# A change to a kernel

A Trainium2 kernel in Tile for eight cores. Each change is traced through the code before it is run; then its result is given, and at the end why.

## The inputs

From the reference program:

~~~python
kernel_name = 'mk_flamingo_gated_d2_seqx_r8_33f818'
~~~

The reference program's inputs, by name, type and shape, before any split over the cores:

~~~text
x: bfloat16 [64, 64, 128]
ctx_1024: bfloat16 [64, 64, 128]
g_xattn: bfloat16 [2]
g_ffn: bfloat16 [2]
L0_xattn_Wg: bfloat16 [128, 8]
L0_xattn_bg: bfloat16 [8]
L0_xattn_W1: bfloat16 [8, 128, 512]
L0_xattn_b1: bfloat16 [8, 512]
L0_xattn_W2: bfloat16 [8, 512, 128]
L0_xattn_b2: bfloat16 [8, 128]
L0_ffn_gate_w: bfloat16 [32, 128]
L0_ffn_gate_bias: bfloat16 [32]
L0_ffn_w_gate: bfloat16 [32, 64, 128]
L0_ffn_w_up: bfloat16 [32, 64, 128]
L0_ffn_w_down: bfloat16 [32, 128, 64]
L0_ffn_sh_gate: bfloat16 [128, 128]
L0_ffn_sh_up: bfloat16 [128, 128]
L0_ffn_sh_down: bfloat16 [128, 128]
L1_xattn_W_Q: bfloat16 [128, 128]
L1_xattn_b_Q: bfloat16 [128]
L1_xattn_W_K: bfloat16 [128, 128]
L1_xattn_b_K: bfloat16 [128]
L1_xattn_W_V: bfloat16 [128, 128]
L1_xattn_b_V: bfloat16 [128]
L1_xattn_W_O: bfloat16 [128, 128]
L1_xattn_b_O: bfloat16 [128]
L1_ffn_W1: bfloat16 [512, 128]
L1_ffn_b1: bfloat16 [512]
L1_ffn_W2: bfloat16 [128, 512]
L1_ffn_b2: bfloat16 [128]
~~~

## The kernel

This version passes the check below.

~~~python
import contextlib
import concourse.bass as bass
import concourse.tile as tile
from concourse import mybir
from concourse.kernels.custom_comms.mesh import tile_mesh_allgather_device
BF = mybir.dt.bfloat16
HF = mybir.dt.float16
F32 = mybir.dt.float32
ALU = mybir.AluOpType
ACT = mybir.ActivationFunctionType
AX = mybir.AxisListType
GROUPS = [list(range(8))]
BIG = 3.0e38
NH = 2
TH = 2
HT = 256
NB = 4
class Engine:
    def __init__(self, sched, name, eng):
        self.sched, self.name, self.eng = sched, name, eng
    def __getattr__(self, method):
        def call(*args, **kw):
            self.sched.add(self.name, getattr(self.eng, method), method, args, kw)
        return call
class Schedule:
    LAT = {"PE": 200, "DVE": 110, "ACT": 120, "POOL": 90, "SP": 60}
    SELF = {"PE": 0, "DVE": 127, "ACT": 110, "POOL": 101, "SP": 0}
    def __init__(self):
        self.ops, self.hist, self.cold = [], {}, True
    @staticmethod
    def box(ap):
        p0, n = ap.start_partition(), ap.partition_size()
        it = mybir.dt.size(ap.dtype)
        row = 1
        for d in ap.tensor.shape[1:]:
            row *= d
        row *= mybir.dt.size(ap.tensor.dtype)
        lo = (ap.offset * it) % row
        hi = lo + it
        pst, pn = ap.ap[0]
        for st, k in ap.ap[1:]:
            hi += st * (k - 1) * it
        return p0, p0 + max(1, (pst * it * (pn - 1)) // row + 1), lo, hi
    def cost(self, eng, method, kw, aps):
        outs = [a for a in aps if a is not None]
        cols = max(a.free_size() for a in outs)
        if eng == "PE":
            n = kw["out"].free_size()
            return max(n * (0.83 if self.cold else 0.515), 27)
        if eng == "DVE":
            if method == "memset":
                return 10 + cols * 0.27
            if method == "reciprocal":
                return 64 + cols * 6.3
            if method == "max":
                return 70 + cols
            if method == "bn_aggr":
                return 75
            two = all(mybir.dt.size(a.dtype) == 2 and "ps" not in a.tensor.name for a in outs)
            return 64 + cols * (0.53 if two and method in ("tensor_tensor", "tensor_copy", "tensor_scalar") else 1.04)
        if eng == "ACT":
            return 97 + cols * 0.745
        if eng == "POOL":
            if method == "tensor_tensor":
                return 664 if kw.get("op") == ALU.pow else 30 + cols * 2.1
            return 60 + cols * 1.0
        return 60
    def add(self, eng, fn, method, args, kw):
        w, r = [], []
        if method == "memset":
            w.append(args[0])
        for k, v in kw.items():
            if hasattr(v, "start_partition") or hasattr(v, "tensor"):
                (w if k in ("out", "accum_out") else r).append(v)
        dma = method == "dma_start"
        acc = method == "matmul" and not kw["start"]
        op = dict(eng=eng, fn=fn, args=args, kw=kw, i=len(self.ops), pred={}, dma=0)
        if dma:
            src, dst = kw["in_"], kw["out"]
            nb = 1
            for d in dst.shape:
                nb *= d
            nb *= 2
            run = src.ap[-1][1] * 2 if src.ap[-1][0] == 1 else 2
            op["dma"] = max(60, nb / (330.0 if run >= 512 else 180.0))
            op["dur"] = 60
            r = []
        else:
            op["dur"] = self.cost(eng, method, kw, w + r)
        me = []
        for ap, wr in [(a, False) for a in r] + [(a, True) for a in w]:
            b = self.box(ap)
            if method == "matmul" and wr and kw["start"]:
                b = (b[0] // 32 * 32, -(-b[1] // 32) * 32, 0, 1 << 20)
            me.append((ap.tensor.name, b, wr, acc and wr))
        for name, b, wr, ac in me:
            for j, b2, wr2, ac2 in reversed(self.hist.get(name, [])):
                if (wr or wr2) and not (ac and ac2) and b[0] < b2[1] and b2[0] < b[1] and b[2] < b2[3] and b2[2] < b[3]:
                    op["pred"][j] = True
        for name, b, wr, ac in me:
            self.hist.setdefault(name, []).append((op["i"], b, wr, ac))
        self.ops.append(op)
    def lat(self, a, b):
        if a["dma"]:
            return 1150
        return self.SELF[a["eng"]] if a["eng"] == b["eng"] else self.LAT[a["eng"]]
    def run(self):
        ops = self.ops
        succ = [[] for _ in ops]
        for op in ops:
            for j in op["pred"]:
                succ[j].append(op["i"])
        prio = [0.0] * len(ops)
        for op in reversed(ops):
            i = op["i"]
            d = op["dur"] + op["dma"]
            prio[i] = d + max([prio[k] + self.lat(op, ops[k]) for k in succ[i]], default=0.0)
        left = [len(op["pred"]) for op in ops]
        ready = [0.0] * len(ops)
        free = {e: 0.0 for e in self.SELF}
        avail = {e: [] for e in free}
        for op in ops:
            if not left[op["i"]]:
                avail[op["eng"]].append(op["i"])
        dma_free = 0.0
        order = []
        while len(order) < len(ops):
            best = None
            for e, lst in avail.items():
                if not lst:
                    continue
                t = max(free[e], min(ready[i] for i in lst))
                c = max((i for i in lst if ready[i] <= t), key=lambda i: (ops[i]["dma"] > 0, -i if ops[i]["dma"] else prio[i], -i))
                if best is None or t < best[0]:
                    best = (t, e, c)
            t, e, i = best
            op = ops[i]
            avail[e].remove(i)
            free[e] = t + op["dur"]
            end = free[e]
            if op["dma"]:
                dma_free = max(dma_free, t + 1000) + op["dma"]
                end = dma_free
            op["t"] = t
            order.append(i)
            for k in succ[i]:
                ready[k] = max(ready[k], end + self.lat(op, ops[k]))
                left[k] -= 1
                if not left[k]:
                    avail[ops[k]["eng"]].append(k)
        for i in order:
            ops[i]["fn"](*ops[i]["args"], **ops[i]["kw"])
        return max(free.values())
def input_shard_spec():
    ax = ("core_a", "core_b", "hbm")
    return {"x": (ax, None, None), "ctx_1024": (ax, None, None)}
def kernel(tc, ins, outs):
    nc = tc.nc
    ins = {k: v[tuple(slice(None) for _ in v.shape)] for k, v in ins.items()}
    out = outs[0][:, :, :]
    with contextlib.ExitStack() as st:
        cst = st.enter_context(tc.sbuf_pool(name="cst", bufs=1))
        pp = st.enter_context(tc.psum_pool(name="pp", bufs=1))
        banks = [pp.tile([128, 512], F32, name="ps%d" % i, tag="ps%d" % i) for i in range(8)]
        turn = {}
        def bank(group, dt):
            k = turn.get(group, 0)
            turn[group] = k + 1
            b = banks[group[k % len(group)]]
            return b[:] if dt == F32 else b[:].bitcast(dt)
        def big(dt=F32):
            return bank((0, 1, 2, 3, 4), dt)
        bigt = big
        def sm(dt=F32):
            return bank((5,), dt)
        def ya():
            return bank((6, 7), F32)
        def yacc():
            return ya()[:, 0:HT].rearrange("p (t d) -> p t d", d=128)
        def c(shape, dt, name):
            return cst.tile(shape, dt, name=name, tag=name)
        works = {}
        def w(shape, dt, name, bufs=2):
            k = turn.get(name, 0)
            turn[name] = k + 1
            key = "%s_%d" % (name, k % bufs)
            if key not in works:
                works[key] = c(shape, dt, key)
            return works[key]
        sch = Schedule()
        V, S, G, PE, SP = [Engine(sch, n, e) for n, e in (("DVE", nc.vector), ("ACT", nc.scalar), ("POOL", nc.gpsimd), ("PE", nc.tensor), ("SP", nc.sync))]
        man = contextlib.ExitStack()
        man.enter_context(tc.manual_schedule(engines=None))
        ctx_s = c([128, NH, TH, 128], BF, "ctx_s")
        SP.dma_start(out=ctx_s[:], in_=ins["ctx_1024"].rearrange("b s d -> (b s) d").rearrange("(h p t) d -> p h t d", h=NH, t=TH))
        x_s = c([128, NH, TH, 128], BF, "x_s")
        SP.dma_start(out=x_s[:], in_=ins["x"].rearrange("b s d -> (b s) d").rearrange("(h p t) d -> p h t d", h=NH, t=TH))
        wg_s = c([128, 8], BF, "wg_s")
        S.dma_start(out=wg_s[:], in_=ins["L0_xattn_Wg"])
        brow = c([1, 4, 128], BF, "brow")
        S.dma_start(out=brow[0:1, 0, 0:8], in_=ins["L0_xattn_bg"].unsqueeze(0))
        w1 = c([128, 8, 512], BF, "w1")
        w1p = c([128, 8, 512], HF, "w1p")
        for g in range(4):
            SP.dma_start(out=w1[:, 2 * g:2 * g + 2, :], in_=ins["L0_xattn_W1"][2 * g:2 * g + 2].rearrange("e d f -> d e f"))
        G.dma_start(out=w1p[127:128, :, :], in_=ins["L0_xattn_b1"].unsqueeze(0))
        kx = c([128, NH * NB, 2, 2, 64], HF, "kx")
        vb = c([128, 32, 3, 2, 8], HF, "vb")
        oneb = c([128, 3, 2, 8], HF, "oneb")
        selc = c([128, 2, 2], F32, "selc")
        msc = c([128, 4], F32, "msc")
        wke = c([128, 2, 4, 2, 16], BF, "wke")
        wqe = c([128, 2, 4, 2, 16], BF, "wqe")
        bke = c([1, 2, 4, 2, 16], BF, "bke")
        bqe = c([1, 2, 4, 2, 16], BF, "bqe")
        nmx = [c([128, 2, 4, 32], HF, "nmx%d" % h) for h in range(NH)]
        onesl = c([1, 512], BF, "onesl")
        onesrow = c([1, 128], BF, "onesrow")
        def make_identity_(t):
            V.memset(t[:], 0.0)
            G.affine_select(out=t[:], in_=t[:], compare_op=ALU.not_equal, fill=1.0, base=0, pattern=[[-1, 128]], channel_multiplier=1)
        dummy = c([128, 2], F32, "dummy")
        V.memset(dummy[:], 0.0)
        warm = c([128, 512], HF, "warm")
        V.memset(warm[:].bitcast(F32), 0.0)
        V.memset(onesrow[:], 1.0)
        V.memset(onesl[:], 1.0)
        V.memset(bke[:], 0.0)
        V.memset(bqe[:], 0.0)
        S.activation(out=dummy[:, 1:2], in_=dummy[:, 0:1], func=ACT.Exp)
        ident = c([128, 128], BF, "ident")
        make_identity_(ident)
        tm = c([128, 128], BF, "tm")
        G.affine_select(out=tm[:], in_=ident[:], compare_op=ALU.not_equal, fill=-1.0, base=-127, pattern=[[0, 128]], channel_multiplier=1)
        identh = c([128, 128], HF, "identh")
        make_identity_(identh)
        mhalf = c([128, TH], F32, "mhalf")
        V.memset(mhalf[:], -0.5)
        m8b = c([128, NH * TH, 8], F32, "m8b")
        V.memset(m8b[:], BIG)
        g8b = [c([128, TH, 8], F32, "g8b%d" % h) for h in range(NH)]
        for h in range(NH):
            V.memset(g8b[h][:], BIG)
        b2r = c([128, 128], BF, "b2r")
        V.memset(b2r[:], 0.0)
        g_s = c([128, 4], BF, "g_s")
        S.dma_start(out=g_s[:, 0:2], in_=ins["g_xattn"].partition_broadcast(128))
        S.dma_start(out=g_s[:, 2:4], in_=ins["g_ffn"].partition_broadcast(128))
        w2 = c([128, 32, 128], BF, "w2")
        w2v = ins["L0_xattn_W2"].rearrange("e f d -> (e f) d").rearrange("(p c) d -> p c d", c=32)
        SP.dma_start(out=w2[:, 0:8, :], in_=w2v[:, 0:8, :])
        SP.dma_start(out=w2[:, 8:32, :], in_=w2v[:, 8:32, :])
        SP.dma_start(out=b2r[0:128:16, :], in_=ins["L0_xattn_b2"])
        gw_s = c([32, 128], BF, "gw_s")
        SP.dma_start(out=gw_s[:], in_=ins["L0_ffn_gate_w"])
        gb_s = c([128, 32], BF, "gb_s")
        SP.dma_start(out=gb_s[:], in_=ins["L0_ffn_gate_bias"].partition_broadcast(128))
        wgn = c([128, 17, 128], BF, "wgn")
        wun = c([128, 17, 128], BF, "wun")
        wdn = c([128, 2048], BF, "wdn")
        wdsn = c([128, 128], BF, "wdsn")
        SP.dma_start(out=wgn[:, 0:16, :], in_=ins["L0_ffn_w_gate"].rearrange("e i d -> (e i) d").rearrange("(p c) d -> p c d", c=16))
        SP.dma_start(out=wun[:, 0:16, :], in_=ins["L0_ffn_w_up"].rearrange("e i d -> (e i) d").rearrange("(p c) d -> p c d", c=16))
        SP.dma_start(out=wgn[:, 16, :], in_=ins["L0_ffn_sh_gate"])
        SP.dma_start(out=wun[:, 16, :], in_=ins["L0_ffn_sh_up"])
        SP.dma_start(out=wdsn[:], in_=ins["L0_ffn_sh_down"])
        f1n = c([128, 512], BF, "f1n")
        SP.dma_start(out=f1n[:], in_=ins["L1_ffn_W1"].rearrange("(p c) d -> p (c d)", c=4))
        f2n = c([128, 512], BF, "f2n")
        SP.dma_start(out=f2n[:], in_=ins["L1_ffn_W2"])
        SP.dma_start(out=wdn[:].rearrange("p (e i) -> p e i", i=64), in_=ins["L0_ffn_w_down"].rearrange("e h i -> h e i"))
        wqkvo = c([128, 4, 128], BF, "wqkvo")
        for i, n in enumerate(("W_K", "W_V", "W_Q", "W_O")):
            SP.dma_start(out=wqkvo[:, i, :], in_=ins["L1_xattn_" + n])
        cols = c([128, 8], BF, "cols")
        SP.dma_start(out=brow[0:1, 3, :], in_=ins["L1_xattn_b_V"].unsqueeze(0))
        for be, n in ((bke, "b_K"), (bqe, "b_Q")):
            for e in range(2):
                SP.dma_start(out=be[0:1, e, :, 0, :], in_=ins["L1_xattn_" + n].rearrange("(g e c) -> e g c", g=4, e=2)[e].unsqueeze(0))
        SP.dma_start(out=cols[:, 4:8], in_=ins["L1_ffn_b1"].rearrange("(p c) -> p c", c=4))
        SP.dma_start(out=brow[0:1, 1, :], in_=ins["L1_xattn_b_O"].unsqueeze(0))
        SP.dma_start(out=brow[0:1, 2, :], in_=ins["L1_ffn_b2"].unsqueeze(0))
        ev_dve = lambda o, i: V.tensor_copy(out=o, in_=i)
        ev_act = lambda o, i: S.copy(out=o, in_=i)
        NT = NH * TH
        wps = ya()
        def keep_warm(n):
            for _ in range(n):
                PE.matmul(out=wps[:], lhsT=warm[:, 0:128], rhs=warm[:], start=True, stop=True)
        stp = [c([128, TH, 9], F32, "stp%d" % i) for i in range(4)]
        for q_ in stp:
            V.memset(q_[:], 0.0)
            V.memset(q_[:, :, 8:9], 128.0 * 1e-5)
        lnk = [0]
        def ln_stats(src, pieces=False):
            stt = stp[lnk[0] % 4]
            lnk[0] += 1
            mv = w([128, TH, 2], F32, "bnmv", 3)
            rs = w([128, TH], F32, "bnrs", 3)
            for t in range(TH):
                V.bn_stats(out=stt[:, t, 0:6], in_=src[:, t, :])
            for t in range(TH):
                V.bn_aggr(out=mv[:, t, :], in_=stt[:, t, :])
            G.tensor_tensor(out=rs[:], in0=mv[:, :, 1], in1=mhalf[:], op=ALU.pow)
            return mv, rs
        def ln_norm(src, st_, one=False):
            mv, rs = st_
            xh = w([128, TH, 128], HF, "xh")
            for t in range(TH):
                V.tensor_scalar(out=xh[:, t, :], in0=src[:, t, :], scalar1=mv[:, t, 0:1], scalar2=rs[:, t:t + 1], op0=ALU.subtract, op1=ALU.mult)
            if one:
                V.memset(xh[:, :, 127:128], 1.0)
            return xh
        def tpose(srcs, get=None):
            dt = srcs[0].dtype
            idt = ident if dt == BF else identh
            p = (get or sm)(dt)
            pv = p[:].rearrange("p (n m) -> p n m", m=128)
            k, m = srcs[0].shape
            for i, s_ in enumerate(srcs):
                PE.transpose(out=pv[0:m, i, 0:k], in_=s_, identity=idt[0:k, 0:k])
            return pv[0:m, 0:len(srcs), 0:k]
        def ln_T(xh, get=None):
            return tpose([xh[:, t, :] for t in range(TH)], get)
        def ln_ev(ps, nm, ev):
            xT = w([128, TH, 128], HF, "xT" + nm)
            ev(xT[:], ps)
            return xT[:].rearrange("p t m -> p (t m)")
        ctxT = c([128, NH, TH, 128], BF, "ctxT")
        cps = tpose([ctx_s[:, h, t, :] for h in range(NH) for t in range(TH)])
        ev_act(ctxT[:].rearrange("p h t m -> p (h t) m"), cps)
        keep_warm(3)
        st1 = [ln_stats(x_s[:, h, :, :]) for h in range(NH)]
        lgp = sm()
        lgv = lgp[:, 0:NT * 8].rearrange("p (t e) -> p t e", e=8)
        for t in range(NT):
            PE.matmul(out=lgv[:, t, :], lhsT=ctxT[:, t // TH, t % TH, :], rhs=wg_s[:], start=True, stop=False)
            PE.matmul(out=lgv[:, t, :], lhsT=onesrow[:], rhs=brow[0:1, 0, 0:8], start=False, stop=True)
        xh1 = [None, None]
        xh1[0] = ln_norm(x_s[:, 0, :, :], st1[0], True)
        def fold(e):
            p = big()
            PE.matmul(out=p[:], lhsT=tm[:], rhs=w1[:, e, :], start=True, stop=True)
            ev_act(w1p[0:127, e, :], p[0:127, :])
        lg = c([128, NT, 8], F32, "lg")
        V.tensor_copy(out=lg[:], in_=lgv)
        fold(0)
        m8 = c([128, NT, 8], F32, "m8")
        for t in range(NT):
            V.max(out=m8[:, t, :], in_=lg[:, t, :])
        ex = c([128, NT, 8], F32, "ex")
        V.tensor_tensor(out=ex[:], in0=lg[:], in1=m8[:, :, 0:1].broadcast_to([128, NT, 8]), op=ALU.subtract)
        V.tensor_copy(out=m8b[:, :, 0:2], in_=m8[:, :, 0:2])
        fold(1)
        S.activation(out=ex[:], in_=ex[:], func=ACT.Exp)
        xT1 = [None, None]
        p = ln_T(xh1[0])
        xh1[1] = ln_norm(x_s[:, 1, :, :], st1[1], True)
        lgr = c([128, NT, 8], F32, "lgr")
        for t in range(NT):
            V.match_replace(out=lgr[:, t, :], in_to_replace=m8b[:, t, :], in_values=lg[:, t, :], imm_value=-BIG)
        xT1[0] = ln_ev(p, "1", ev_dve)
        fold(2)
        fold(3)
        msk = c([128, NT, 8], F32, "msk")
        V.tensor_tensor(out=msk[:], in0=lg[:], in1=lgr[:], op=ALU.not_equal)
        p = ln_T(xh1[1])
        V.tensor_tensor(out=msk[:], in0=msk[:], in1=ex[:], op=ALU.mult)
        fold(4)
        s1 = c([128, NT], F32, "s1")
        V.tensor_reduce(out=s1[:], in_=msk[:], axis=AX.X, op=ALU.add)
        V.reciprocal(out=s1[:], in_=s1[:])
        xT1[1] = ln_ev(p, "1", ev_dve)
        V.tensor_tensor(out=msk[:], in0=msk[:], in1=s1[:].unsqueeze(2).broadcast_to([128, NT, 8]), op=ALU.mult)
        c1r = c([128, NT, 8, 16], HF, "c1r")
        V.tensor_copy(out=c1r[:].rearrange("p t e r -> p (t e) r"), in_=msk[:].rearrange("p t e -> p (t e)").unsqueeze(2).broadcast_to([128, NT * 8, 16]))
        fold(5)
        fold(6)
        cb1 = c([128, NT, 128], HF, "cb1")
        p = tpose([c1r[:, t, :, :].rearrange("p e r -> p (e r)") for t in range(NT)])
        ev_dve(cb1[:], p)
        fold(7)
        keep_warm(1)
        tg = c([128, 4], F32, "tg")
        G.memset(wke[:], 0.0)
        G.memset(wqe[:], 0.0)
        for h in range(NH):
            G.memset(nmx[h][:], 0.0)
        sv_ = selc[:].rearrange("p e h -> p (e h)")
        G.tensor_tensor(out=sv_, in0=ident[:, 16:20], in1=ident[:, 52:56], op=ALU.add)
        G.tensor_tensor(out=sv_, in0=sv_, in1=ident[:, 88:92], op=ALU.add)
        G.tensor_tensor(out=sv_, in0=sv_, in1=ident[:, 124:128], op=ALU.add)
        G.memset(vb[:].rearrange("p a e h d -> p (a e h d)").bitcast(F32), 0.0)
        G.memset(oneb[:], 0.0)
        G.memset(oneb[0:64, 0:3:2, 0, :], 1.0)
        G.memset(oneb[64:128, 0:3:2, 1, :], 1.0)
        w1f = w1p[:].rearrange("p e f -> p (e f)")
        x1 = c([128, NH, TH, 128], F32, "x1")
        def moe1(h, plan):
            yv = yacc()
            cb = cb1[:, h * TH:(h + 1) * TH, :].rearrange("p t m -> p (t m)").unsqueeze(1).broadcast_to([128, 2, HT])
            pend = []
            def second():
                q, hs = pend.pop(0)
                for f in range(2):
                    for t in range(TH):
                        PE.matmul(out=yv[:, t, :], lhsT=hs[:, f, t * 128:(t + 1) * 128], rhs=w2[:, 2 * q + f, :], start=False,
                                  stop=(q == 15 and f == 1), skip_group_check=True)
            fin = []
            def finish():
                a, b = fin.pop(0)
                V.tensor_tensor(out=a[:], in0=b[:], in1=cb, op=ALU.mult)
            for q in range(16):
                hp = big()
                hv = hp[:].rearrange("p (f t) -> p f t", f=2)
                for f in range(2):
                    PE.matmul(out=hv[:, f, :], lhsT=w1f[:, 2 * q + f::32], rhs=xT1[h], start=True, stop=True)
                if q == 1:
                    for t in range(TH):
                        PE.matmul(out=yv[:, t, :], lhsT=cb1[:, h * TH + t, :], rhs=b2r[:], start=(t == 0), stop=False, skip_group_check=True)
                hs = w([128, 2, HT], HF, "hs", 7)
                old = len(fin)
                if plan[q] == "D":
                    V.scalar_tensor_tensor(out=hs[:], in0=hv, scalar=0.0, in1=cb, op0=ALU.max, op1=ALU.mult)
                else:
                    hr = w([128, 2, HT], HF, "hr", 6)
                    S.activation(out=hr[:], in_=hv, func=ACT.Relu)
                    if plan[q] == "P":
                        G.tensor_tensor(out=hs[:], in0=hr[:], in1=cb, op=ALU.mult)
                    else:
                        fin.append((hs, hr))
                yield
                if old:
                    finish()
                pend.append((q, hs))
                if len(pend) > 4:
                    second()
                yield
            while fin:
                finish()
            while len(pend) > 1:
                second()
                yield
            second()
            for t in range(TH):
                V.scalar_tensor_tensor(out=x1[:, h, t, :], in0=yv[:, t, :], scalar=tg[:, 0:1], in1=x_s[:, h, t, :], op0=ALU.mult, op1=ALU.add)
        x2 = c([128, NH, TH, 128], F32, "x2")
        gwT = c([128, 32], BF, "gwT")
        wgT = c([128, 17, 128], BF, "wgT")
        wuT = c([128, 17, 128], BF, "wuT")
        wdT = c([128, 17, 128], BF, "wdT")
        def prep2():
            S.activation(out=tg[:], in_=g_s[:], func=ACT.Tanh)
            ev_act(gwT[:].unsqueeze(1), tpose([gw_s[:]], bigt))
            yield
            k = 0
            for wn, wT, g0, g1 in ((wgn, wgT, 0, 8), (wun, wuT, 0, 8), (wgn, wgT, 8, 16), (wun, wuT, 8, 16),
                                   (wdn, wdT, 0, 8), (wdn, wdT, 8, 16), (wgn, wgT, 16, 17), (wun, wuT, 16, 17), (wdn, wdT, 16, 17)):
                if wn is wdn:
                    src = [wdsn[:]] if g0 == 16 else [wdn[:, i::16] for i in range(g0, g1)]
                else:
                    src = [wn[:, i, :] for i in range(g0, g1)]
                p = tpose(src, bigt)
                yield
                (ev_dve if k in (0, 2) else ev_act)(wT[:, g0:g1, :], p)
                k += 1
                yield
        def gate2(h, out):
            xv = x1[:, h, :, :]
            st_ = ln_stats(xv)
            yield
            yield
            yield
            yield
            xh = ln_norm(xv, st_)
            yield
            p = ln_T(xh)
            yield
            xT = ln_ev(p, "2", ev_dve)
            yield
            lp = sm()
            lv = lp[:, 0:TH * 32].rearrange("p (t e) -> p t e", e=32)
            for t in range(TH):
                PE.matmul(out=lv[:, t, :], lhsT=xT[:, t * 128:(t + 1) * 128], rhs=gwT[:], start=True, stop=True)
            out.append(xT)
            yield
            sc = w([128, TH, 32], F32, "sc")
            S.activation(out=sc[:], in_=lv, func=ACT.Tanh, scale=0.5)
            yield
            V.tensor_scalar(out=sc[:], in0=sc[:], scalar1=0.5, scalar2=0.5, op0=ALU.mult, op1=ALU.add)
            yield
            sb = w([128, TH, 32], F32, "sb")
            V.tensor_tensor(out=sb[:], in0=sc[:], in1=gb_s[:].unsqueeze(1).broadcast_to([128, TH, 32]), op=ALU.add)
            yield
            sv = sb[:].rearrange("p t (g a b) -> p (t g) a b", a=2, b=2)
            NG = TH * 8
            mx = w([128, NG, 2], F32, "mx")
            mn = w([128, NG, 2], F32, "mn")
            V.tensor_tensor(out=mx[:], in0=sv[:, :, :, 0], in1=sv[:, :, :, 1], op=ALU.max)
            yield
            V.tensor_tensor(out=mn[:], in0=sv[:, :, :, 0], in1=sv[:, :, :, 1], op=ALU.min)
            yield
            t1 = w([128, NG], F32, "t1")
            t2 = w([128, NG], F32, "t2")
            t3 = w([128, NG], F32, "t3")
            gs = w([128, TH, 8], F32, "gs")
            V.tensor_tensor(out=t1[:], in0=mx[:, :, 0], in1=mx[:, :, 1], op=ALU.max)
            yield
            V.tensor_tensor(out=t2[:], in0=mx[:, :, 0], in1=mx[:, :, 1], op=ALU.min)
            yield
            V.tensor_tensor(out=t3[:], in0=mn[:, :, 0], in1=mn[:, :, 1], op=ALU.max)
            yield
            V.tensor_tensor(out=t2[:], in0=t2[:], in1=t3[:], op=ALU.max)
            yield
            V.tensor_tensor(out=gs[:].rearrange("p t g -> p (t g)"), in0=t1[:], in1=t2[:], op=ALU.add)
            yield
            g8 = w([128, TH, 8], F32, "g8")
            gr = w([128, TH, 8], F32, "gr")
            for t in range(TH):
                V.max(out=g8[:, t, :], in_=gs[:, t, :])
                yield
            V.tensor_copy(out=g8b[h][:, :, 0:4], in_=g8[:, :, 0:4])
            yield
            for t in range(TH):
                V.match_replace(out=gr[:, t, :], in_to_replace=g8b[h][:, t, :], in_values=gs[:, t, :], imm_value=-BIG)
                yield
            V.tensor_tensor(out=gr[:], in0=gr[:], in1=gs[:], op=ALU.not_equal)
            yield
            mk = w([128, TH, 32], F32, "mk")
            V.tensor_tensor(out=mk[:].rearrange("p t (g a) -> p (t g) a", a=4), in0=sb[:].rearrange("p t (g a) -> p (t g) a", a=4),
                            in1=gr[:].rearrange("p t g -> p (t g)").unsqueeze(2).broadcast_to([128, NG, 4]), op=ALU.mult)
            yield
            e8 = w([128, TH, 8], F32, "e8")
            er = w([128, TH, 32], F32, "er")
            for t in range(TH):
                V.max(out=e8[:, t, :], in_=mk[:, t, :])
                yield
            for t in range(TH):
                V.match_replace(out=er[:, t, :], in_to_replace=e8[:, t, :], in_values=mk[:, t, :], imm_value=-BIG)
                yield
            V.tensor_tensor(out=er[:], in0=er[:], in1=mk[:], op=ALU.not_equal)
            yield
            V.tensor_tensor(out=er[:], in0=er[:], in1=sc[:], op=ALU.mult)
            yield
            s2 = w([128, TH], F32, "s2")
            V.tensor_reduce(out=s2[:], in_=er[:], axis=AX.X, op=ALU.add)
            yield
            V.tensor_scalar(out=s2[:], in0=s2[:], scalar1=1e-20, scalar2=0.4, op0=ALU.add, op1=ALU.mult)
            yield
            V.reciprocal(out=s2[:], in_=s2[:])
            yield
            V.tensor_tensor(out=er[:], in0=er[:], in1=s2[:].unsqueeze(2).broadcast_to([128, TH, 32]), op=ALU.mult)
            yield
            c2r = w([128, TH, 32, 4], HF, "c2r")
            V.tensor_copy(out=c2r[:].rearrange("p t e r -> p (t e) r"), in_=er[:].rearrange("p t e -> p (t e)").unsqueeze(2).broadcast_to([128, TH * 32, 4]))
            yield
            p = tpose([c2r[:, t, :, :].rearrange("p e r -> p (e r)") for t in range(TH)])
            yield
            yield
            cb2 = w([128, TH, 128], HF, "cb2")
            ev_dve(cb2[:], p)
            out.append(cb2[:].rearrange("p t m -> p (t m)").unsqueeze(1).broadcast_to([128, 2, HT]))
        def moe2(h, xT, cb2, plan, last=None):
            yv = yacc()
            order = [(16, 17)] + [(i, i + 2) for i in range(0, 16, 2)]
            pend = []
            fin = []
            def second():
                oi, c0, n, aw = pend.pop(0)
                for k in range(n):
                    for t in range(TH):
                        PE.matmul(out=yv[:, t, :], lhsT=aw[:, k, t * 128:(t + 1) * 128], rhs=wdT[:, c0 + k, :],
                                  start=(oi == 0 and k == 0 and t == 0), stop=(oi == 8), skip_group_check=True)
            def finish():
                a, b, d = fin.pop(0)
                V.tensor_tensor(out=a[:], in0=b[:], in1=d[:], op=ALU.mult)
            for oi, (c0, c1_) in enumerate(order):
                n = c1_ - c0
                guv = [big()[:].rearrange("p (k t) -> p k t", k=2) for _ in range(2)]
                for i, wT in enumerate((wgT, wuT)):
                    for k in range(n):
                        PE.matmul(out=guv[i][:, k, :], lhsT=wT[:, c0 + k, :], rhs=xT, start=True, stop=True)
                sg = w([128, 2, HT], HF, "sg", 6)
                S.activation(out=sg[:, 0:n, :], in_=guv[0][:, 0:n, :], func=ACT.Silu)
                if oi == 8 and last is not None:
                    last()
                aw = w([128, 2, HT], HF, "aw", 6)
                if c0 == 16:
                    yield
                    V.tensor_tensor(out=aw[:, 0:n, :], in0=guv[1][:, 0:n, :], in1=sg[:, 0:n, :], op=ALU.mult)
                    yield
                else:
                    av = w([128, 2, HT], HF, "av", 6)
                    how = plan[oi - 1]
                    if how != "D":
                        uh = w([128, 2, HT], HF, "uh", 4)
                        S.copy(out=uh[:], in_=guv[1])
                    yield
                    if len(fin) > 1:
                        finish()
                        yield
                    (G if how == "P" else V).tensor_tensor(out=av[:], in0=(guv[1] if how == "D" else uh[:]), in1=cb2, op=ALU.mult)
                    fin.append((aw, av, sg))
                    yield
                pend.append((oi, c0, n, aw))
                if len(pend) > 3:
                    second()
                yield
            while fin:
                finish()
                yield
            while len(pend) > 1:
                second()
            second()
            for t in range(TH):
                V.scalar_tensor_tensor(out=x2[:, h, t, :], in0=yv[:, t, :], scalar=tg[:, 2:3], in1=x1[:, h, t, :], op0=ALU.mult, op1=ALU.add)
        cdup = c([128, 8, 2, TH, 32], BF, "cdup")
        for h in range(NH):
            for t in range(TH):
                G.tensor_copy(out=cdup[:, h * NB:(h + 1) * NB, :, t, :],
                              in_=ctxT[:, h, t, :].rearrange("p (b j) -> p b j", j=32).unsqueeze(2).broadcast_to([128, NB, 2, 32]))
        def prep3a():
            for wt, i in ((wke, 0), (wqe, 2)):
                G.tensor_copy(out=wt[:, :, :, 0, :], in_=wqkvo[:, i, :].rearrange("p (g e c) -> p e g c", g=4, e=2))
            V.tensor_reduce(out=msc[:], in_=ident[:].rearrange("p (g x d) -> p x g d", x=4, d=8), axis=AX.XY, op=ALU.add)
        def prep3():
            cb_ = ctxT[:].rearrange("p h t (b j) -> p h b t j", b=NB)
            for e in range(2):
                kp = big()
                for h in range(NH):
                    PE.matmul(out=kp[:, h * HT:(h + 1) * HT], lhsT=wke[:, e].rearrange("p g z c -> p (g z c)"), rhs=cb_[:, h], start=(h == 0), stop=False, skip_group_check=True)
                PE.matmul(out=kp[:], lhsT=bke[0:1, e].rearrange("p g z c -> p (g z c)"), rhs=onesl[:], start=False, stop=True, skip_group_check=True)
                yield
                yield
                for i in range(2):
                    S.activation(out=kx[:, :, e, i, :], in_=kp[:].rearrange("p (b k) -> p b k", k=64), func=ACT.Identity, scale=msc[:, i:i + 1], bias=selc[:, e, i:i + 1])
                    yield
                    yield
            for b4 in range(2):
                vp = big()
                PE.matmul(out=vp[:], lhsT=onesrow[:], rhs=brow[0:1, 3, :].unsqueeze(1).broadcast_to([1, 4, 128]), start=True, stop=False, skip_group_check=True)
                for b in range(4):
                    bb = b4 * 4 + b
                    PE.matmul(out=vp[:, b * 128:(b + 1) * 128], lhsT=cdup[:, bb].rearrange("p a t j -> p (a t j)"), rhs=wqkvo[:, 1, :],
                              start=False, stop=(b == 3), skip_group_check=True)
                vv = vp[:].rearrange("p (bj e h d) -> p bj e h d", bj=16, e=2, h=2)
                yield
                for hh in range(2):
                    S.copy(out=vb[64 * hh:64 * hh + 64, b4 * 16:(b4 + 1) * 16, 0:3:2, hh, :], in_=vv[64 * hh:64 * hh + 64, :, :, hh, :])
                yield
        x3 = c([128, NH, TH, 128], F32, "x3")
        def attn_q(h, out):
            xv = x2[:, h, :, :]
            qps = ya()
            qpv = qps[:].rearrange("p (e m) -> p e m", e=2)
            for e in range(2):
                PE.matmul(out=qpv[:, e, :], lhsT=bqe[0:1, e].rearrange("p g z c -> p (g z c)"), rhs=onesl[:, 0:HT], start=(e == 0), stop=False, skip_group_check=True)
            st_ = ln_stats(xv)
            yield
            yield
            xh = ln_norm(xv, st_)
            yield
            p = ln_T(xh)
            yield
            xT = ln_ev(p, "3", ev_dve)
            yield
            xb = xT.rearrange("p (t b j) -> p b t j", t=TH, b=NB)
            for e in range(2):
                PE.matmul(out=qpv[:, e, :], lhsT=wqe[:, e].rearrange("p g z c -> p (g z c)"), rhs=xb, start=False, stop=True, skip_group_check=True)
            yield
            q0 = w([128, 2, NB, 64], HF, "q0")
            S.copy(out=q0[:, 0].rearrange("p b q -> p (b q)"), in_=qpv[:, 0])
            V.tensor_copy(out=q0[:, 1].rearrange("p b q -> p (b q)"), in_=qpv[:, 1])
            yield
            nm = w([128, 2, 4, 4], HF, "nm")
            sps = [big() for g in range(4)]
            for e in range(2):
                for b in range(NB):
                    for g in range(4):
                        PE.matmul(out=sps[g][64 * (b % 2):64 * (b % 2) + 64, (2 * (b // 2) + e) * 128:(2 * (b // 2) + e + 1) * 128],
                                  lhsT=q0[32 * g:32 * g + 32, e, b, :], rhs=kx[32 * g:32 * g + 32, h * NB + b, e].rearrange("p i k -> p (i k)"),
                                  start=True, stop=True, skip_group_check=True, tile_position=(32 * g, 64 * (b % 2)))
            yield
            for g in range(4):
                V.tensor_reduce(out=nm[:, :, g, :], in_=sps[g][:].rearrange("p (a x k) -> p a x k", a=2, k=64), axis=AX.X, op=ALU.max, negate=True)
                yield
            V.tensor_copy(out=nmx[h][:, :, :, 16:32], in_=nm[:].rearrange("p a g x -> p a (g x)").unsqueeze(2).broadcast_to([128, 2, 4, 16]))
            yield
            for e in range(2):
                for bp in range(2):
                    PE.matmul(out=qpv[:, e, bp * 128:(bp + 1) * 128], lhsT=nmx[h][:, bp].rearrange("p g x -> p (g x)"), rhs=identh[:],
                              start=False, stop=True, skip_group_check=True)
            yield
            qx = w([128, 2, NB, 64], HF, "qx")
            S.copy(out=qx[:, 0].rearrange("p b q -> p (b q)"), in_=qpv[:, 0])
            (V.tensor_copy if h == 0 else S.copy)(out=qx[:, 1].rearrange("p b q -> p (b q)"), in_=qpv[:, 1])
            out.append(qx)
            yield
        def attn_s(h, qx):
            sps = [big() for g in range(4)]
            spv = [p[:].rearrange("p (a e b q) -> p a e b q", a=2, e=2, b=2) for p in sps]
            for b in range(NB):
                for e in range(2):
                    for g in range(4):
                        PE.matmul(out=spv[g][:, b // 2, e, b % 2, :], lhsT=kx[32 * g:32 * g + 32, h * NB + b, e].rearrange("p i k -> p (i k)"),
                                  rhs=qx[32 * g:32 * g + 32, e, b, :], start=True, stop=True, skip_group_check=True, tile_position=(32 * g, 0))
            yield
            cs = ya()
            cv = cs[:].rearrange("p (s b q) -> p s b q", s=2, b=NB)
            cT = w([128, TH, NB, 32], HF, "cT")
            rc = w([128, HT], F32, "rc")
            pts = [[], []]
            for a in range(2):
                for g in range(4):
                    pT = w([128, 2, 2, 64], HF, "pT", 16)
                    S.activation(out=pT[:], in_=spv[g][:, a], func=ACT.Exp, scale=float(8.0 ** -0.5))
                    pts[a].append(pT)
            yield
            for a in range(2):
                for e in range(2):
                    for g in range(4):
                        PE.matmul(out=cs[32 * g:32 * g + 32, HT + 128 * a:HT + 128 * (a + 1)], lhsT=oneb[:, e:e + 2].rearrange("p e h d -> p (e h d)"),
                                  rhs=pts[a][g][:, e].rearrange("p b q -> p (b q)"), start=(a == 0 and e == 0), stop=(e == 1), skip_group_check=True, tile_position=(0, 32 * g))
                for b in range(2):
                    for e in range(2):
                        for g in range(4):
                            PE.matmul(out=cv[32 * g:32 * g + 32, 0, 2 * a + b, :], lhsT=vb[:, (h * NB + 2 * a + b) * 4 + g, e:e + 2].rearrange("p e h d -> p (e h d)"),
                                      rhs=pts[a][g][:, e, b, :], start=False, stop=(e == 1), skip_group_check=True, tile_position=(0, 32 * g))
                yield
            for a in range(2):
                V.reciprocal(out=rc[:, 128 * a:128 * (a + 1)], in_=cs[:, HT + 128 * a:HT + 128 * (a + 1)])
                V.tensor_tensor(out=cT[:, :, 2 * a:2 * a + 2, :].rearrange("p t b j -> p b t j"), in0=cv[:, 0, 2 * a:2 * a + 2, :].rearrange("p b (t j) -> p b t j", t=TH),
                                in1=rc[:, 128 * a:128 * (a + 1)].rearrange("p (b t j) -> p b t j", b=2, t=TH), op=ALU.mult)
                yield
            ov = sm()
            o2 = ov[:, 0:HT].rearrange("p (t d) -> p t d", t=TH)
            for t in range(TH):
                PE.matmul(out=o2[:, t, :], lhsT=onesrow[:], rhs=brow[0:1, 1, :], start=True, stop=False, skip_group_check=True)
                PE.matmul(out=o2[:, t, :], lhsT=cT[:, t].rearrange("p b j -> p (b j)"), rhs=wqkvo[:, 3, :], start=False, stop=True, skip_group_check=True)
            yield
            for t in range(TH):
                V.scalar_tensor_tensor(out=x3[:, h, t, :], in0=o2[:, t, :], scalar=tg[:, 1:2], in1=x2[:, h, t, :], op0=ALU.mult, op1=ALU.add)
            yield
        f1T = c([128, 4, 128], BF, "f1T")
        f2T = c([128, 4, 128], BF, "f2T")
        def prep4():
            ones_f = c([128, 128], F32, "ones_f")
            G.memset(ones_f[:], 1.0 / 65536.0)
            asum = c([128, 2], F32, "asum")
            for i, src in enumerate((f1n, f2n)):
                ab = w([128, 512], BF, "ab")
                S.activation(out=ab[:], in_=src[:], func=ACT.Abs, accum_out=asum[:, i:i + 1])
                yield
            scp = big()
            PE.matmul(out=scp[:, 0:2], lhsT=ones_f[:], rhs=asum[:], start=True, stop=True)
            yield
            thr = c([128, 4], F32, "thr")
            V.tensor_scalar(out=thr[:, 0:2], in0=scp[:, 0:2], scalar1=1e-8, scalar2=0.5, op0=ALU.max, op1=ALU.mult)
            V.tensor_scalar(out=thr[:, 2:4], in0=scp[:, 0:2], scalar1=1e-8, scalar2=-0.5, op0=ALU.max, op1=ALU.mult)
            fts = []
            for i, src in enumerate((f1n, f2n)):
                neg = w([128, 512], BF, "neg")
                V.tensor_scalar(out=neg[:], in0=src[:], scalar1=thr[:, 2 + i:3 + i], scalar2=None, op0=ALU.is_lt)
                ft = w([128, 512], BF, "ft")
                V.tensor_scalar(out=ft[:], in0=src[:], scalar1=thr[:, i:i + 1], scalar2=None, op0=ALU.is_gt)
                G.tensor_tensor(out=ft[:], in0=ft[:], in1=neg[:], op=ALU.subtract)
                fts.append(ft)
                yield
            yield
            yield
            for i, (ft, dst) in enumerate(((fts[0], f1T), (fts[1], f2T))):
                p = tpose([ft[:, k * 128:(k + 1) * 128] for k in range(4)] if i == 0 else [ft[:, k::4] for k in range(4)], bigt)
                yield
                ev_act(dst[:], p)
        mine = [c([128, TH, 128], BF, "mine%d" % h) for h in range(NH)]
        every = [c([128, 8, TH * 128], BF, "every%d" % h) for h in range(NH)]
        of = out.rearrange("b s d -> (b s) d").rearrange("(r h p t) d -> h r p t d", r=8, h=NH, t=TH)
        def ffn(h):
            xv = x3[:, h, :, :]
            st_ = ln_stats(xv)
            yield
            yield
            xh = ln_norm(xv, st_)
            yield
            p = ln_T(xh)
            yield
            xT = ln_ev(p, "4", ev_dve)
            yield
            gh = w([128, 4, HT], HF, "gh")
            for f in range(4):
                hp = big()
                PE.matmul(out=hp[:, 0:HT], lhsT=f1T[:, f, :], rhs=xT, start=True, stop=True)
                S.activation(out=gh[:, f, :], in_=hp[:, 0:HT], func=ACT.Gelu, bias=cols[:, 4 + f:5 + f])
            ov = yacc()
            for t in range(TH):
                PE.matmul(out=ov[:, t, :], lhsT=onesrow[:], rhs=brow[0:1, 2, :], start=(t == 0), stop=False, skip_group_check=True)
            for f in range(4):
                for t in range(TH):
                    PE.matmul(out=ov[:, t, :], lhsT=gh[:, f, t * 128:(t + 1) * 128], rhs=f2T[:, f, :], start=False, stop=(f == 3), skip_group_check=True)
            yield
            V.scalar_tensor_tensor(out=mine[h][:], in0=ov, scalar=tg[:, 3:4], in1=x3[:, h, :, :], op0=ALU.mult, op1=ALU.add)
        def send(h):
            tile_mesh_allgather_device(tc, every[h][:], mine[h][:].rearrange("p t d -> p (t d)"), "R p f -> S p R f", replica_groups=GROUPS)
            for r in range(8):
                (nc.sync if r % 2 else nc.scalar).dma_start(out=of[h, r], in_=every[h][:, r, :].rearrange("p (t d) -> p t d", t=TH))
        def step(g, n=1):
            for _ in range(n):
                if next(g, "end") == "end":
                    return False
            return True
        def chain(*gs):
            for g in gs:
                yield from g
        def run(*gs):
            for g in gs:
                while step(g):
                    pass
        def weave(main, *sides):
            q = 0
            due = [0.0] * len(sides)
            while step(main):
                for i, (g, q0_, n) in enumerate(sides):
                    if q >= q0_:
                        due[i] += n
                        while due[i] >= 1:
                            step(g)
                            due[i] -= 1
                q += 1
        def late(n, f):
            for _ in range(n):
                yield
            f()
        ax = chain(prep2(), prep4(), prep3())
        weave(moe1(0, "DAPDAPADPADAPADA"), (ax, 5, 0.5), (late(20, prep3a), 0, 1))
        ga, gb = [], []
        g0 = gate2(0, ga)
        weave(moe1(1, "DAPDAPADPADAPADA"), (g0, 0, 1), (ax, 0, 0.7))
        run(g0, ax)
        g1 = gate2(1, gb)
        weave(moe2(0, *ga, plan="PPAPPAPP"), (g1, 0, 1.5))
        run(g1)
        qa, qb = [], []
        a0 = attn_q(0, qa)
        def table(func):
            S.activation(out=dummy[:, 1:2], in_=dummy[:, 0:1], func=func)
        weave(moe2(1, *gb, plan="PAPAPAPA", last=lambda: table(ACT.Exp)), (a0, 0, 0.6))
        run(a0)
        a1 = attn_q(1, qb)
        s0 = attn_s(0, *qa)
        f0 = ffn(0)
        step(a1)
        step(s0, 2)
        step(a1, 5)
        step(s0, 2)
        step(a1, 1)
        step(a1, 1)
        step(a1, 5)
        step(a1, 2)
        s1_ = attn_s(1, *qb)
        step(s1_, 2)
        step(s0, 2)
        step(s0, 2)
        step(s1_, 1)
        step(f0, 1)
        step(s1_, 1)
        step(f0, 2)
        step(s1_, 1)
        step(f0, 1)
        step(s1_, 1)
        step(f0, 1)
        step(s1_, 2)
        step(f0, 1)
        f1 = ffn(1)
        step(f1, 1)
        run(f0)
        run(f1)
        sch.run()
        man.close()
        send(0)
        send(1)
~~~

## The check

Each version is built for the chip and then run in the instruction-level simulator with its race detector on. The run must end, and the outputs must be finite and agree with the reference within bounds. A version can fail by a data race, a semaphore race, a deadlock, NaN or inf, wrong values, a read of memory that it has not written, or a refusal by the build. The simulator fills memory that was never written with NaN and refuses most reads of bytes that still belong to an earlier tile. Tile gives a tile its slot at its first write; tiles of one tag take their slots in the order in which the code first writes them, while other ready work may be reordered; a deadlock over slots is found when the kernel is built. The race detector takes semaphore waits and drains, with what follows from them, as order. Queue order serves between TensorE's matmuls and transposes, except in the row-tile case below; on another engine it does not order a compute instruction's write after an earlier compute instruction's read, whatever the distance. It also counts as data races, when nothing orders them, two engines on one PSUM bank and 32-partition quadrant, reads included; two matmuls from different row tiles of one tiling mode into one bank and quadrant; and two Pool instructions in which different Q7 cores both read or both write the same 16 partitions, the cores being counted from each operand's start partition. A wait on an engine's compute instruction covers its earlier compute instructions. Most reads of SBUF or PSUM bytes last written under another tensor's name are refused, padding included.

## Change 1, to the kernel above

~~~diff
--- before.py
+++ after.py
@@ -23,8 +23,9 @@
             self.sched.add(self.name, getattr(self.eng, method), method, args, kw)
         return call
 class Schedule:
-    LAT = {"PE": 200, "DVE": 110, "ACT": 120, "POOL": 90, "SP": 60}
+    LAT = {"PE": 200, "DVE": 130, "ACT": 140, "POOL": 90, "SP": 60}
     SELF = {"PE": 0, "DVE": 127, "ACT": 110, "POOL": 101, "SP": 0}
+    TABLE = {"Silu": "silu", "Exp": "exp", "Gelu": "gelu"}
     def __init__(self):
         self.ops, self.hist, self.cold = [], {}, True
     @staticmethod
@@ -56,7 +57,7 @@
                 return 70 + cols
             if method == "bn_aggr":
                 return 75
-            two = all(mybir.dt.size(a.dtype) == 2 and "ps" not in a.tensor.name for a in outs)
+            two = all(mybir.dt.size(a.dtype) == 2 for a in outs)
             return 64 + cols * (0.53 if two and method in ("tensor_tensor", "tensor_copy", "tensor_scalar") else 1.04)
         if eng == "ACT":
             return 97 + cols * 0.745
@@ -74,7 +75,8 @@
                 (w if k in ("out", "accum_out") else r).append(v)
         dma = method == "dma_start"
         acc = method == "matmul" and not kw["start"]
-        op = dict(eng=eng, fn=fn, args=args, kw=kw, i=len(self.ops), pred={}, dma=0)
+        table = self.TABLE.get(str(kw.get("func", "")).split(".")[-1]) if eng == "ACT" else None
+        op = dict(table=table, eng=eng, fn=fn, args=args, kw=kw, i=len(self.ops), pred={}, dma=0)
         if dma:
             src, dst = kw["in_"], kw["out"]
             nb = 1
@@ -95,7 +97,8 @@
             me.append((ap.tensor.name, b, wr, acc and wr))
         for name, b, wr, ac in me:
             for j, b2, wr2, ac2 in reversed(self.hist.get(name, [])):
-                if (wr or wr2) and not (ac and ac2) and b[0] < b2[1] and b2[0] < b[1] and b[2] < b2[3] and b2[2] < b[3]:
+                bank = name.startswith("ps") and self.ops[j]["eng"] != eng
+                if (wr or wr2) and not (ac and ac2) and b[0] < b2[1] and b2[0] < b[1] and (bank or (b[2] < b2[3] and b2[2] < b[3])):
                     op["pred"][j] = True
         for name, b, wr, ac in me:
             self.hist.setdefault(name, []).append((op["i"], b, wr, ac))
@@ -122,7 +125,8 @@
         for op in ops:
             if not left[op["i"]]:
                 avail[op["eng"]].append(op["i"])
-        dma_free = 0.0
+        dma_free = hw_free = 0.0
+        table = None
         order = []
         while len(order) < len(ops):
             best = None
@@ -135,11 +139,17 @@
                     best = (t, e, c)
             t, e, i = best
             op = ops[i]
+            if op["table"] and op["table"] != table:
+                table = op["table"]
+                free[e] = t + 1283
+                continue
             avail[e].remove(i)
             free[e] = t + op["dur"]
             end = free[e]
             if op["dma"]:
-                dma_free = max(dma_free, t + 1000) + op["dma"]
+                hw_free = max(hw_free, t) + 360
+                free[e] = hw_free
+                dma_free = max(dma_free, hw_free + 650) + op["dma"]
                 end = dma_free
             op["t"] = t
             order.append(i)
@@ -196,9 +206,9 @@
         x_s = c([128, NH, TH, 128], BF, "x_s")
         SP.dma_start(out=x_s[:], in_=ins["x"].rearrange("b s d -> (b s) d").rearrange("(h p t) d -> p h t d", h=NH, t=TH))
         wg_s = c([128, 8], BF, "wg_s")
-        S.dma_start(out=wg_s[:], in_=ins["L0_xattn_Wg"])
+        SP.dma_start(out=wg_s[:], in_=ins["L0_xattn_Wg"])
         brow = c([1, 4, 128], BF, "brow")
-        S.dma_start(out=brow[0:1, 0, 0:8], in_=ins["L0_xattn_bg"].unsqueeze(0))
+        SP.dma_start(out=brow[0:1, 0, 0:8], in_=ins["L0_xattn_bg"].unsqueeze(0))
         w1 = c([128, 8, 512], BF, "w1")
         w1p = c([128, 8, 512], HF, "w1p")
         for g in range(4):
@@ -244,8 +254,8 @@
         b2r = c([128, 128], BF, "b2r")
         V.memset(b2r[:], 0.0)
         g_s = c([128, 4], BF, "g_s")
-        S.dma_start(out=g_s[:, 0:2], in_=ins["g_xattn"].partition_broadcast(128))
-        S.dma_start(out=g_s[:, 2:4], in_=ins["g_ffn"].partition_broadcast(128))
+        SP.dma_start(out=g_s[:, 0:2], in_=ins["g_xattn"].partition_broadcast(128))
+        SP.dma_start(out=g_s[:, 2:4], in_=ins["g_ffn"].partition_broadcast(128))
         w2 = c([128, 32, 128], BF, "w2")
         w2v = ins["L0_xattn_W2"].rearrange("e f d -> (e f) d").rearrange("(p c) d -> p c d", c=32)
         SP.dma_start(out=w2[:, 0:8, :], in_=w2v[:, 0:8, :])
@@ -450,7 +460,6 @@
         wuT = c([128, 17, 128], BF, "wuT")
         wdT = c([128, 17, 128], BF, "wdT")
         def prep2():
-            S.activation(out=tg[:], in_=g_s[:], func=ACT.Tanh)
             ev_act(gwT[:].unsqueeze(1), tpose([gw_s[:]], bigt))
             yield
             k = 0
@@ -705,8 +714,6 @@
                         PE.matmul(out=spv[g][:, b // 2, e, b % 2, :], lhsT=kx[32 * g:32 * g + 32, h * NB + b, e].rearrange("p i k -> p (i k)"),
                                   rhs=qx[32 * g:32 * g + 32, e, b, :], start=True, stop=True, skip_group_check=True, tile_position=(32 * g, 0))
             yield
-            cs = ya()
-            cv = cs[:].rearrange("p (s b q) -> p s b q", s=2, b=NB)
             cT = w([128, TH, NB, 32], HF, "cT")
             rc = w([128, HT], F32, "rc")
             pts = [[], []]
@@ -716,20 +723,23 @@
                     S.activation(out=pT[:], in_=spv[g][:, a], func=ACT.Exp, scale=float(8.0 ** -0.5))
                     pts[a].append(pT)
             yield
+            css = []
             for a in range(2):
+                cs = big()
+                css.append(cs)
                 for e in range(2):
                     for g in range(4):
-                        PE.matmul(out=cs[32 * g:32 * g + 32, HT + 128 * a:HT + 128 * (a + 1)], lhsT=oneb[:, e:e + 2].rearrange("p e h d -> p (e h d)"),
-                                  rhs=pts[a][g][:, e].rearrange("p b q -> p (b q)"), start=(a == 0 and e == 0), stop=(e == 1), skip_group_check=True, tile_position=(0, 32 * g))
+                        PE.matmul(out=cs[32 * g:32 * g + 32, HT:HT + 128], lhsT=oneb[:, e:e + 2].rearrange("p e h d -> p (e h d)"),
+                                  rhs=pts[a][g][:, e].rearrange("p b q -> p (b q)"), start=(e == 0), stop=(e == 1), skip_group_check=True, tile_position=(0, 32 * g))
                 for b in range(2):
                     for e in range(2):
                         for g in range(4):
-                            PE.matmul(out=cv[32 * g:32 * g + 32, 0, 2 * a + b, :], lhsT=vb[:, (h * NB + 2 * a + b) * 4 + g, e:e + 2].rearrange("p e h d -> p (e h d)"),
+                            PE.matmul(out=cs[32 * g:32 * g + 32, 64 * b:64 * b + 64], lhsT=vb[:, (h * NB + 2 * a + b) * 4 + g, e:e + 2].rearrange("p e h d -> p (e h d)"),
                                       rhs=pts[a][g][:, e, b, :], start=False, stop=(e == 1), skip_group_check=True, tile_position=(0, 32 * g))
                 yield
             for a in range(2):
-                V.reciprocal(out=rc[:, 128 * a:128 * (a + 1)], in_=cs[:, HT + 128 * a:HT + 128 * (a + 1)])
-                V.tensor_tensor(out=cT[:, :, 2 * a:2 * a + 2, :].rearrange("p t b j -> p b t j"), in0=cv[:, 0, 2 * a:2 * a + 2, :].rearrange("p b (t j) -> p b t j", t=TH),
+                V.reciprocal(out=rc[:, 128 * a:128 * (a + 1)], in_=css[a][:, HT:HT + 128])
+                V.tensor_tensor(out=cT[:, :, 2 * a:2 * a + 2, :].rearrange("p t b j -> p b t j"), in0=css[a][:, 0:128].rearrange("p (b t j) -> p b t j", b=2, t=TH),
                                 in1=rc[:, 128 * a:128 * (a + 1)].rearrange("p (b t j) -> p b t j", b=2, t=TH), op=ALU.mult)
                 yield
             ov = sm()
@@ -830,8 +840,11 @@
             for _ in range(n):
                 yield
             f()
+        sch.cold = False
+        def early():
+            S.activation(out=tg[:], in_=g_s[:], func=ACT.Tanh)
         ax = chain(prep2(), prep4(), prep3())
-        weave(moe1(0, "DAPDAPADPADAPADA"), (ax, 5, 0.5), (late(20, prep3a), 0, 1))
+        weave(moe1(0, "DAPDAPADPADAPADA"), (late(6, early), 0, 1), (ax, 5, 0.5), (late(20, prep3a), 0, 1))
         ga, gb = [], []
         g0 = gate2(0, ga)
         weave(moe1(1, "DAPDAPADPADAPADA"), (g0, 0, 1), (ax, 0, 0.7))
@@ -845,20 +858,20 @@
             S.activation(out=dummy[:, 1:2], in_=dummy[:, 0:1], func=func)
         weave(moe2(1, *gb, plan="PAPAPAPA", last=lambda: table(ACT.Exp)), (a0, 0, 0.6))
         run(a0)
+        sch.cold = True
         a1 = attn_q(1, qb)
         s0 = attn_s(0, *qa)
         f0 = ffn(0)
         step(a1)
         step(s0, 2)
         step(a1, 5)
-        step(s0, 2)
+        step(s0, 4)
         step(a1, 1)
         step(a1, 1)
         step(a1, 5)
         step(a1, 2)
         s1_ = attn_s(1, *qb)
         step(s1_, 2)
-        step(s0, 2)
         step(s0, 2)
         step(s1_, 1)
         step(f0, 1)
~~~

### Trace

1. Hunks in diff order.
- `LAT`, the new `TABLE`, `two`: cost numbers only.
- `table=` is added to each op's dict.
- `bank = name.startswith("ps") and ...`: extra edges on tensors ps0..ps7.
- `run`: an ACT table stall, `hw_free`, and `free[e]` for DMAs.
- Four DMAs move from `S` to `SP`: wg_s, brow slot 0, two halves of g_s.
- The Tanh into `tg` leaves `prep2` and becomes `early`.
- `attn_s`: `cs = ya()` (banks 6, 7) becomes one `big()` (banks 0-4) per `a`, held in `css`; columns and start flags change.
- `sch.cold` is set False, then True.
- Tail steps: `step(s0, 4)` replaces a 2, and one `step(s0, 2)` goes.

2. Can the new edges make a cycle or fail a lookup? `self.ops[j]` is read for j already in `hist`; the current op is appended to `ops` and `hist` only afterwards, so j < i. Every edge points backwards. The `(wr or wr2) and not (ac and ac2)` part is kept, and `bank or (...)` only widens the column test, so no old edge is lost. The emitted order remains topological.

3. Can the table stall spin for ever? `if op["table"] and op["table"] != table:` sets the table, pushes `free["ACT"]` by 1283 and repeats without removing the op. On the next visit the same op matches and is issued, unless a higher-priority op with another table has become ready meanwhile. Each such switch needs a new ready op above the last one in priority, and ops are finite. Copy, Tanh, Relu and Identity have table None and never stall. The loop ends.

4. `hw_free` and `free[e] = hw_free` delay SP, ACT and POOL in the model; `end` still exceeds the issue time. No edge depends on these. Model times choose only among ready ops, so order between dependent ops is untouched.

5. The moved DMAs. wg_s [128,8] and brow[0:1,0,0:8] have no earlier writer; g_s has none either. Their readers (`rhs=wg_s[:]`, `rhs=brow[0:1, 0, 0:8]`, `in_=g_s[:]`) come later in the code and match the DMA `out` by name and box, so each has an edge, and Tile adds the semaphore. They are plain copies without cast or transpose; the Trainium skill sends plain DMAs to SP or ACT alike. Legal.

6. Is `tg` written before its first read in code order? `late(6, early)` yields on its first six steps and calls `f()` on the seventh. It steps once per main step from q = 0. moe1(0) has 32 yields in its q loop before the final `scalar=tg[:, 0:1]`, so the Tanh is added on main step 7, far ahead. Later readers tg[:,1:2], [:,2:3], [:,3:4] follow. g_s is DMAed long before. `prep2` keeps its yield count, so `ax` hands out `bigt` banks at the same points as before.

7. New `cs` operands. `cs` is a [128,512] F32 AP. Sum matmuls go to rows 32g..32g+31, columns 256..383; rhs pts[a][g][:, e] is 2*64 = 128 columns; lhsT `oneb[:, e:e+2]` is 2*2*8 = 32. Value matmuls go to columns 64b..64b+63, so 0..127. Reads: `css[a][:, HT:HT+128]` and `css[a][:, 0:128]` split as b=2, t=2, j=32, which equals 128 and matches the old order (q = 32t + j). Both regions are fully written. rc keeps columns 128a..128a+127. One PSUM input per DVE instruction.

8. Are the accumulate bits right? For each a and g, e = 0 has `start=(e == 0)`. By the Trainium skill's PSUM page, that clears the bits of the whole 2 KiB bank on quadrant g. Then columns 0..127 on that quadrant are clear: a value matmul (start False) overwrites first, and the other e adds. `Schedule` may swap accumulating matmuls, since `ac and ac2` gives no edge; but the start's box is widened to 0..1<<20 over its quadrant, so all accumulating ones stay behind it. With a = 1 on its own bank, start is needed there, and is set. Either order of the two e terms of a value matmul gives the same sum.

9. Does a `big()` rotation destroy live data? Order of emission: attn_s steps are 1 scores (4 banks), 2 exps, 3 and 4 cs for a = 0, 1, 5 and 6 reciprocals and products, 7 output matmul, 8 x3. attn_q's step 8 takes 4 banks, 9-12 reduce them.
- `step(a1)`: s1, no big. `step(s0, 2)`: four banks taken and read by the exps.
- `step(a1, 5)`: a1 steps 2-6, bank 5 only.
- `step(s0, 4)`: two banks taken, written and read.
- a1 steps 7, 8: four banks, then `step(a1, 5)` is 9-13, all reduced; `step(a1, 2)` is 14, 15, filling qb.
- `step(s1_, 2)`: four taken, read by exps. `step(s0, 2)`: steps 7, 8.
- s1_ step 3 takes X, step 4 takes Y, step 5 reads X, step 6 reads Y; f0 in between runs its steps 1-4, which take only bank 5.
- f0 step 6 takes four more, after both reads.
At most four allocations separate any write from its last read, and none of them overwrites live data.

10. Was the removed `step(s0, 2)` needed? s0 now gets 2+4+2 = 8 steps, ending in x3[0] before `step(f0, 1)`, which reads it. s1_ gets 2+1+1+1+1+2 = 8; x3[1] exists before `step(f1, 1)`. Complete.

11. Bank 5: f0's `ln_T` (step 4) is evacuated at step 5, before s1_ step 7 writes o2 there. In the s0 case, a1 step 4 is read at step 5, ahead of s0 step 7. Clean.

12. `ya` parity with two fewer calls: wps 6, moe1 7 and 6, moe2 7 and 6, attn_q(0) 7, attn_q(1) 6, f0 7, f1 6. At f0 step 6, bank 7's attn_q(0) was read out before `run(a0)`, in the weave with moe2(1); at f1, bank 6's attn_q(1) was read at a1 step 15. Nothing live is hit.

13. Bank conflicts and row tiles. Scores sit one row group g per bank (`spv[g]`, `sps[g]`). cs matmuls use all 128 rows at `tile_position=(0, 32 * g)`, hence row tile 0 only. When a cs takes an old score bank (a = 1 of s0 takes bank of score g = 0, four back), its start's widened box conflicts with both ACT exps reading that bank, so a semaphore wait stands between the two row modes. The next score user waits likewise on the DVE reads. Within one cs bank, PE writes finish before `V.reciprocal`: the accumulating writes of columns 0..127 also now have a bank edge to it by the `bank` test, and the product reads follow on DVE.

14. `sch.cold` only feeds `cost` at `add`. No tile, tag or SBUF size is added; `css` uses existing banks.

15. Weighing: no fault was found. The riskiest new access is cs in the shared `big` ring, where a bank reused too early would give wrong values; `step(s0, 4)` and the s1_/f0 interleave close it, with `start=(e == 0)` clearing each new bank. The residue is the new engine order that the altered model gives, which keeps every recorded dependency. The forecast is a pass.

Verdict before the run: it passes the check (chance of passing: 88 in 100).

### Result

The version passed the check.

## Why change 1 passed

A near version produced NaN or inf:

~~~text
concourse.bass_interp.WorkerFailure: Worker process crashed during simulation: 1 (exit code 1), 2 (exit code 1), 3 (exit code 1), 4 (exit code 1), 5 (exit code 1), 6 (exit code 1), 7 (exit code 1), 8 (exit code 1)
Worker 1 raised bass_rust.NonfiniteError: the PE array's copy of I-1375's weights has 20 nonfinite elements, 0.1220703125%
(The other workers' errors are in this exception's `raised`, and on stderr.)
~~~

From that version to this one:

~~~diff
--- before.py
+++ after.py
@@ -866,5 +866,5 @@
         step(s0, 2)
         step(a1, 5)
-        step(s0, 2)
+        step(s0, 4)
         step(a1, 1)
         step(a1, 1)
@@ -873,5 +873,4 @@
         s1_ = attn_s(1, *qb)
         step(s1_, 2)
-        step(s0, 2)
         step(s0, 2)
         step(s1_, 1)
~~~

`attn_s` now takes each `cs` from the five-bank ring `big()`, and `Schedule` derives edges only from the order in which operations are added. A bank retaken before its read is added is therefore overwritten with every dependency kept.

The near version did this. `step(s0, 2)` added only the two matmul stages, taking ring slots k and k+1. Step 8 of `a1`, `sps = [big() for g in range(4)]`, then took k+2 to k+5, and k+5 is the bank of `css[0]`. The first step of `s1_` took k+6 to k+9, and k+6 is the bank of `css[1]`. Only later did `V.reciprocal(out=rc[:, 128 * a:128 * (a + 1)], in_=css[a][:, HT:HT + 128])` read, so it inverted score values instead of softmax sums.

The message fits: 20 nonfinite elements at 0.1220703125% means 16384 weights, the 128 by 128 of `lhsT=cT[:, t].rearrange("p b j -> p (b j)")`. That I-1375 is this matmul is only likely, since the message names no tensor.

`step(s0, 4)` adds both reciprocal and product stages before `a1` takes its four banks. The removed `step(s0, 2)` only balances the count: 2 + 4 + 2 = 8. For `s1_`, both reads come before `f0` step 6 takes banks. The rule comes from the code.

On a chip. No chip run of this version is shown, and a pass in the simulator leaves that open.

The trace in hindsight. The forecast was right. Step 9 decided it: it walked the ring and found that `step(s0, 4)` leaves both cs banks "taken, written and read" before the next four are taken. Step 15 named the same line as the closing one.

Two details are false, and neither touches the conclusion. Step 4 counts ACT among the engines that the DMA terms delay, but the diff moves all four `S.dma_start` calls to `SP`, so only SP and POOL issue DMAs through `Schedule`. Step 13 says that `a = 1` of s0 takes the bank of score g = 0, "four back". With the scores of s0 at slots m to m+3, its two cs banks are m+4 and m+5, so it is five allocations back; the same bank results and the conclusion stands.

The pass settles for the simulator the doubt left in step 15, the new engine order from the altered model. No step rested on left-out lines.

To carry over. When a result moves into a shared rotating set of PSUM banks, and dependencies come from the order in which generator steps add operations, count the allocations added between its write and its last read: the read must be added before its bank comes round again, here at the fifth later allocation.
